# A change to a kernel

A Trainium2 kernel in raw Bass. Each change is traced through the code before it is run; then its result is given, and at the end why.

## The inputs

From the reference program:

~~~python
kernel_name = 'mk_metaformer_d2_conv_nhwc128_r2_1d9582'
~~~

The reference program's inputs, by name, type and shape:

~~~text
x: float32 [1, 128, 128, 64]
L0_conv_mask: float32 [1, 128, 128]
L0_conv_gamma: float32 [64]
L0_conv_beta: float32 [64]
L0_conv_Wq: float32 [64, 128]
L0_conv_Wk: float32 [64, 128]
L0_conv_Wv: float32 [64, 128]
L0_conv_Wb: float32 [64, 4]
L0_conv_Wu: float32 [64, 128]
L0_conv_bu: float32 [128]
L0_conv_Wo: float32 [128, 64]
L0_conv_bo: float32 [64]
L0_ffn_W: float32 [64, 64]
L0_ffn_V: float32 [64, 64]
L0_ffn_gamma: float32 [64]
L0_ffn_beta: float32 [64]
L1_conv_in_w: float32 [256, 64]
L1_conv_conv_w: float32 [128, 4]
L1_conv_conv_b: float32 [128]
L1_conv_x_w: float32 [36, 128]
L1_conv_dt_w: float32 [128, 4]
L1_conv_dt_b: float32 [128]
L1_conv_A_log: float32 [128, 16]
L1_conv_D: float32 [128]
L1_conv_out_w: float32 [64, 128]
L1_ffn_router_w: float32 [64, 8]
L1_ffn_router_b: float32 [8]
L1_ffn_expert_w: float32 [8, 64, 64]
L1_ffn_expert_b: float32 [8, 64]
~~~

## The kernel

This version passes the check below. Parts that the changes do not touch are left out, as marked.

~~~python
import numpy as np
from contextlib import ExitStack
import concourse.bass as bass
from concourse import mybir
F32 = mybir.dt.float32
BF16 = mybir.dt.bfloat16
I32 = mybir.dt.int32
ACT = mybir.ActivationFunctionType
ALU = mybir.AluOpType
AX = mybir.AxisListType
S = 128
Q = 128
D = 64
T = S * Q
GR = 4
# ... lines 16 to 20 left out
def need(eng, sem, count):
    if not (isinstance(count, int) and count <= 0):
        eng.wait_ge(sem, count)
class Chain:
    def __init__(self, eng, sem):
        self.eng, self.sem, self.n = eng, sem, 0
    def __call__(self, ins):
        self.n += 1
        ins.then_inc(self.sem, 1)
# ... lines 30 to 34 left out
class Core:
    def __init__(self, nc, ctx):
        self.nc, self.used = nc, []
        def sb(name, shape, dt=F32):
            return ctx.enter_context(nc.sbuf_tensor(name, shape, dt))
        self.x = sb("x_tok", [Q, S, D])
        self.ident = sb("ident", [128, 128])
        self.one = sb("one_col", [128, 1])
    def sem(self, name):
        self.used.append(self.nc.alloc_semaphore(name=name))
        return self.used[-1]
# ... lines 46 to 49 left out
def identity_stage(nc, c):
    with ExitStack() as ctx:
# ... lines 52 to 55 left out
        def _(pool):
            nc.gpsimd.memset(c.ident[:, :], 0.0).then_inc(blank, 1)
# ... lines 58 to 62 left out
def norm_stage(nc, c, name, var_scale, var_add, evacuate, halves=1, twice=False, load=None, more_loads=None,
               more_sets=None, before=None, use=None, keep=None):
    CR, RING = 8, 4
# ... lines 66 to 70 left out
    with ExitStack() as ctx:
        def sb(n, shape):
            return ctx.enter_context(nc.sbuf_tensor(name + n, shape, F32))
# ... lines 74 to 78 left out
        ps = ctx.enter_context(nc.psum_tensor(name + "_ps", [128, RING, GT], F32))
        sem = lambda n: c.sem(name + n)
        summed, centred, squared, spread, rooted, inverted, scaled, turned, taken, set_, more = (
            sem("_" + n) for n in ("summed", "centred", "squared", "spread", "rooted", "inverted", "scaled", "turned",
                                   "taken", "set", "more"))
        loaded = [sem("_loaded%d" % j) for j in range(RING)] if load is not None else None
# ... lines 85 to 90 left out
        def run(eng, step):
            def body(i, has):
                for j in range(RING):
                    step(i, i * RING + j, j, has(j))
            body(0, lambda j: lambda lag: lag <= j)
            body(1, lambda j: lambda lag: lag <= RING + j)
            with eng.Fori(2, NCH // RING) as i:
                body(i, lambda j: lambda lag: True)
            for d in range(LAGS):
                step(None, NCH + d, d, lambda lag: LAGS >= lag > d)
# ... lines 101 to 119 left out
        def _(dve):
            def step(i, k, j, has):
# ... lines 122 to 126 left out
                if has(2):
                    dve.wait_ge(rooted, k - 1)
                    need(dve, scaled, k - 2 - RING + 1)
                    nc.vector.reciprocal(std[:, (j - 2) % RING, :], std[:, (j - 2) % RING, :]).then_inc(inverted, 1)
# ... lines 131 to 141 left out
        def _(act):
            def step(i, k, j, has):
# ... lines 144 to 147 left out
                if has(1):
# ... lines 149 to 151 left out
                    nc.scalar.activation(std[:, b, :], squares[:, b, :], ACT.Sqrt, bias=add[:, :],
                                         scale=var_scale / D).then_inc(rooted, 1)
# ... lines 154 to 165 left out
        def _(pool):
            def step(i, k, j, has):
                if has(2):
# ... lines 169 to 175 left out
                    nc.gpsimd.tensor_tensor(out[:, b, :, 0:wide, :], src.to_broadcast(shape) if twice else src, rstd,
                                            ALU.mult).then_inc(scaled, 1)
# ... lines 178 to 181 left out
            if more_sets is not None:
                pool.wait_ge(scaled, NCH)
                pool.wait_ge(set_, (2 if wide == 1 else 1) + more_sets(set_))
        @block.tensor
        def _(pe):
            def step(i, k, j, has):
                if has(2):
                    slot = (j - 2) % RING
                    pe.wait_ge(scaled, k - 1)
                    for b in range(GPC):
                        need(pe, taken, (k - 2) * GPC + b - RING + 1)
                        bank = ps[:, ((j - 2) * GPC + b) % RING, :]
                        for r in range(GR):
                            ins = nc.tensor.transpose(bank[:, r * Q:(r + 1) * Q],
                                                      out[:, slot, b * GR + r, :, :].rearrange("q a d -> q (a d)"),
                                                      c.ident[:, :])
                        ins.then_inc(turned, 1)
# ... lines 199 to 208 left out
def attention_stage(nc, c, A, x_in):
    with ExitStack() as ctx:
        def sb(name, shape, dt=F32):
            return ctx.enter_context(nc.sbuf_tensor(name, shape, dt))
# ... lines 213 to 253 left out
        with ExitStack() as bctx:
# ... lines 255 to 268 left out
            pb = bctx.enter_context(nc.sbuf_tensor("at_pb", [Q, HEADS, S], F32))
            psb = bctx.enter_context(nc.psum_tensor("at_psb", [128, HEADS, 128], F32))
# ... lines 271 to 275 left out
            def _(pe):
# ... lines 277 to 280 left out
                for h in range(HEADS):
                    ins = nc.tensor.transpose(psb[:, h, :], pb[:, h, :], c.ident[:, :])
                ins.then_inc(turned, 1)
            @block.scalar
            def _(act):
                act.wait_ge(paired, S)
                nc.scalar.copy(pb[:, :, :], pairs[:, :, :].rearrange("v q h -> v h q")).then_inc(copied, 1)
# ... lines 288 to 313 left out
def attention_rows(nc, c, xT, xg, wq, wk, wvu, wo, bo_all, maskT, bias):
    with ExitStack() as ctx:
        def sb(name, shape, dt=F32):
            return ctx.enter_context(nc.sbuf_tensor(name, shape, dt))
# ... lines 318 to 320 left out
        gate = sb("ar_gate", [128, GR, 128])
# ... lines 322 to 330 left out
        ps_p = ctx.enter_context(nc.psum_tensor("ar_psp", [128, GT], F32))
        ps_v = ctx.enter_context(nc.psum_tensor("ar_psv", [128, 512], F32))
        ps_t = ctx.enter_context(nc.psum_tensor("ar_pst", [128, 512], F32))
# ... lines 334 to 339 left out
        sem = lambda n: c.sem("ar_" + n)
# ... lines 341 to 360 left out
        def _(pe):
            def project(g, k, which, pair):
# ... lines 363 to 376 left out
            def turn(r, j):
                pe.wait_ge(exped, r + 1)
                need(pe, e_taken, r)
                for h in range(HEADS):
                    ins = nc.tensor.transpose(ps_t[:, h * 128:(h + 1) * 128], ex[:, j % 2, h, :], c.ident[:, :])
                ins.then_inc(e_turned, 1)
            def attend(r, j):
# ... lines 384 to 387 left out
                for h in range(HEADS):
                    ins = nc.tensor.matmul(o_v[:, h, :], lhsT=exT[:, j % 2, h * 128:(h + 1) * 128],
                                           rhs=va[:, j, h, :], start=True, stop=True)
                ins.then_inc(o_made, 1)
            def turn_output(r, j):
                pe.wait_ge(scaled, r + 1)
                need(pe, o_taken, r)
                nc.tensor.transpose(o_t, og2[:, j % 2, :], c.ident[:, :]).then_inc(o_turned, 1)
# ... lines 396 to 419 left out
        def _(dve):
# ... lines 421 to 441 left out
            def normalise(r, j):
# ... lines 443 to 446 left out
                nc.vector.tensor_tensor(og2[:, b, :].rearrange("p (h c) -> p h c", h=HEADS),
                                        og[:, b, :].rearrange("p (h c) -> p h c", h=HEADS),
                                        rs[:, b, :].rearrange("p (h a) -> p h a", a=1).to_broadcast([128, HEADS, HC]),
                                        ALU.mult).then_inc(scaled, 1)
# ... lines 451 to 484 left out
        def _(act):
            def take(g, k, which):
                act.wait_ge(g_proj, 2 * g + which + 1)
                need(act, scored, GR * (g - 1))
                if which == 0:
                    for h in range(HEADS):
                        p = slice(HC * h, HC * (h + 1))
                        ins = nc.scalar.activation(qd[p, k, :, h, :], ps_p[p, :].rearrange("p (j v) -> p j v", j=GR),
                                                   ACT.Copy, scale=SCALE)
                else:
                    ins = nc.scalar.copy(kT[:, k, :], ps_p[:, :])
                ins.then_inc(g_taken, 1)
            def values(r, j):
                act.wait_ge(vu_made, r + 1)
                need(act, o_made, r - 3)
                nc.scalar.copy(va[:, j, :, 0:HC], ps_v[:, 0:128].rearrange("p (h c) -> p h c", h=HEADS)).then_inc(v_taken, 1)
                need(act, gated, r - 3)
                nc.scalar.activation(gate[:, j, :], ps_v[:, 128:256], ACT.Tanh, scale=0.5).then_inc(g_made, 1)
            def take_turned(r, j):
                act.wait_ge(e_turned, r + 1)
                need(act, o_made, r - 1)
                nc.scalar.copy(exT[:, j % 2, :], ps_t[:, :]).then_inc(e_taken, 1)
            def take_output(r, j):
                act.wait_ge(o_turned, r + 1)
                need(act, y_made, r - 1)
                nc.scalar.copy(ogT[:, j % 2, :], o_t).then_inc(o_taken, 1)
            def exponentiate(r, j):
                act.wait_ge(shifted, r + 1)
                need(act, e_turned, r - 1)
                nc.scalar.activation(ex[:, j % 2, :, :], sc[:, j, :, :], ACT.Exp).then_inc(exped, 1)
# ... lines 515 to 529 left out
def recurrence_stage(nc, c, W, V, gamma, beta):
# ... lines 531 to 534 left out
    with ExitStack() as ctx:
        def sb(name, shape, dt=F32):
            return ctx.enter_context(nc.sbuf_tensor(name, shape, dt))
# ... lines 538 to 554 left out
        with ExitStack() as bctx:
# ... lines 556 to 558 left out
            ps = bctx.enter_context(nc.psum_tensor("rn_psw", [128, 2, 512], F32))
# ... lines 560 to 589 left out
            def _(pe):
                pe.wait_ge(loaded, 128)
                nc.tensor.transpose(pt[:, 0:128], wd[:, :], c.ident[:, :])
                nc.tensor.transpose(pt[:, 128:256], vd[:, :], c.ident[:, :]).then_inc(turned, 1)
# ... lines 594 to 605 left out
                nc.tensor.transpose(pt[:, 0:128], wd[:, :], c.ident[:, :]).then_inc(turned, 1)
# ... lines 607 to 637 left out
        with ExitStack() as sctx:
# ... lines 639 to 656 left out
            def _(pe):
# ... lines 658 to 662 left out
                drive(pe, 0, 0, first=True).then_inc(summed, 1)
# ... lines 664 to 682 left out
                nc.tensor.transpose(pf[0:1, 0:128], worst[:, :], c.ident[:, :]).then_inc(worst_turned, 1)
# ... lines 684 to 743 left out
        with ExitStack() as octx:
            ring = octx.enter_context(nc.sbuf_tensor("rn_ring", [128, 2, GR, Q], F32))
            ps = octx.enter_context(nc.psum_tensor("rn_pso", [128, 2, GR, 2, D], F32))
# ... lines 747 to 750 left out
            cs = Q // L * GR
            @block.scalar
            def _(act):
                def group(g, k):
                    need(act, turned, g - 1)
                    nc.scalar.copy(ring[:, k, :, :].rearrange("p b (c j) -> p (b c) j", j=L),
# ... lines 757 to 763 left out
            def _(pe):
                def group(g, k):
                    pe.wait_ge(copied, g + 1)
                    need(pe, added, 2 * (g - 1))
                    for j in range(GR):
                        ins = nc.tensor.transpose(ps[:, k, j, :, :].rearrange("p a d -> p (a d)"),
                                                  ring[:, k, j, :], c.ident[:, :])
                    ins.then_inc(turned, 1)
# ... lines 772 to 781 left out
                        dve.wait_ge(turned, g + 1)
                        for half in range(2):
                            rows = c.x[:, bass.ds(g * GR + half * (S // 2), GR), :]
                            nc.vector.tensor_tensor(rows, rows, ps[:, k, :, half, :], ALU.add).then_inc(added, 1)
                dve.wait_ge(added, 2 * groups)
INNER, STATES, RANK, TAPS = 128, 16, 4, 4
# ... lines 788 to 801 stand in the diff
            return ctx.enter_context(nc.sbuf_tensor(name, shape, dt))
        k = dict(
            taps=sb("ss_taps", [128, 2, 2, INNER]),
            z=sb("ss_wz", [D, INNER]), bc=sb("ss_wbc", [INNER, BCW]), dt=sb("ss_wdt", [INNER, INNER]),
            out=sb("ss_wout", [INNER, D]), cb=sb("ss_cb", [INNER, 1]), db=sb("ss_db", [INNER, 1]),
            dd=sb("ss_D", [INNER, 1]), dg=sb("ss_dg", [INNER, INNER]), A=sb("ss_A", [INNER, STATES]),
            sel=sb("ss_sel", [3 * STATES, STATES], BF16))
        zero = sb("ss_zero", [D, PAD + 1])
        with ExitStack() as wctx:
            def wsb(name, shape, dt=F32):
                return wctx.enter_context(nc.sbuf_tensor(name, shape, dt))
            inx, inz = wsb("sw_inx", [INNER, D]), wsb("sw_inz", [INNER, D])
            cw, xw, dtw = wsb("sw_cw", [INNER, TAPS]), wsb("sw_xw", [RANK + BCW, INNER]), wsb("sw_dtw", [RANK, INNER])
            al, ow = wsb("sw_al", [INNER, STATES]), wsb("sw_ow", [D, INNER])
            tp = wsb("sw_tp", [INNER, 2, 2, 2, D])
            ps = wctx.enter_context(nc.psum_tensor("sw_ps", [128, 4, 512], F32))
            sem = lambda s: c.sem("sw_" + s)
            loaded, cleared, scaled, turned, copied, exped = (sem(s) for s in ("loaded", "cleared", "scaled",
# ... lines 820 to 822 left out
            def _(sp):
                n = 0
                with nc.allow_non_contiguous_dma(reason="512 weights"):
                    for dst, src in ((inx[:, :], W["in_w"][0:INNER, :]), (inz[:, :], W["in_w"][INNER:2 * INNER, :]),
# ... lines 827 to 835 left out
            def _(pool):
# ... lines 837 to 839 left out
                for part, at in enumerate((0, STATES, 2 * STATES)):
                    nc.gpsimd.affine_select(out=k["sel"][:, :], in_=k["sel"][:, :], compare_op=ALU.not_equal,
                                            fill=1.0, base=-at, pattern=[[-1, STATES]],
# ... lines 843 to 845 left out
            def _(act):
                act.wait_ge(loaded, 160)
                nc.scalar.activation(al[:, :], al[:, :], ACT.Exp).then_inc(exped, 1)
            @block.vector
            def _(dve):
                dve.wait_ge(loaded, 160)
                order = (((3, 2), (1, 0)), ((2, 3), (0, 1)))
                for way in range(2):
                    for pair in range(2):
                        for half in range(2):
                            tap = order[way][pair][half]
                            nc.vector.tensor_scalar(tp[:, way, pair, half, :], inx[:, :], cw[:, tap:tap + 1], None,
                                                    ALU.mult).then_inc(scaled, 1)
# ... lines 859 to 867 left out
                nc.vector.tensor_copy(k["bc"][:, :], ps[:, 1, 256 + RANK:256 + RANK + BCW]).then_inc(copied, 1)
                nc.vector.tensor_copy(k["dt"][:, :], ps[:, 2, 0:128]).then_inc(copied, 1)
                nc.vector.tensor_scalar(k["dg"][:, :], c.ident[:, :], k["dd"][:, :], None, ALU.mult).then_inc(copied, 1)
                dve.wait_ge(copied, 10)
            @block.tensor
            def _(pe):
                pe.wait_ge(scaled, 8)
                for way in range(2):
                    for pair in range(2):
                        nc.tensor.transpose(ps[:, 0, (2 * way + pair) * 128:(2 * way + pair + 1) * 128],
                                            tp[:, way, pair, :, :].rearrange("p a d -> p (a d)"), c.ident[:, :])
                nc.tensor.transpose(ps[0:D, 1, 0:128], inz[:, :], c.ident[:, :])
                nc.tensor.transpose(ps[:, 1, 128:128 + D], ow[:, :], c.ident[0:D, 0:D])
                nc.tensor.transpose(ps[:, 1, 256:256 + RANK + BCW], xw[:, :], c.ident[0:RANK + BCW, 0:RANK + BCW])
                nc.tensor.matmul(ps[:, 2, 0:128], lhsT=xw[0:RANK, :], rhs=dtw[:, :], start=True,
                                 stop=True).then_inc(turned, 1)
        with ExitStack() as nctx:
            SLOTS = 4
            turned_n = nctx.enter_context(nc.sbuf_tensor("ss_turned", [D, SLOTS, GT], F32))
            kept = [c.sem("ss_kept%d" % j) for j in range(SLOTS)]
            edged = c.sem("ss_edged")
            def evacuate(g, ps, slot, turn):
                need(nc.scalar, kept[slot], turn if isinstance(turn, int) and turn <= 0 else 16 * turn)
                return nc.scalar.copy(turned_n[:, slot, :], ps[0:D, :])
            def keep(sp, taken):
                with nc.allow_non_contiguous_dma(reason="the zeros beside the first and the last token"):
                    for at in (0, T + PAD + 1):
                        sp.dma_start(nd[:, at:at + PAD + 1 - (at > 0)], zero[:, 0:PAD + 1 - (at > 0)]).then_inc(edged, 16)
                for g in range(NG):
                    sp.wait_ge(taken, g + 1)
                    sp.dma_start(nd[:, PAD + 1 + g * GT:PAD + 1 + (g + 1) * GT],
                                 turned_n[:, g % SLOTS, :]).then_inc(kept[g % SLOTS], 16)
                sp.wait_ge(edged, 32)
                for j in range(SLOTS):
                    sp.wait_ge(kept[j], 16 * (NG // SLOTS))
            norm_stage(nc, c, "ss_n", 1.0, 1e-6, evacuate, keep=keep)
        for way in range(2):
            scan_direction(nc, c, nd, k, way, y_scratch, rows[way], split[way])
def scan_direction(nc, c, nd, k, way, y_scratch, rows, split):
# ... lines 907 to 913 stand in the diff
        def sem(name):
            return c.sem(N + name)
        ns = sb("n", [128, 2, TC + 2 * PAD])
        xc, dt, dtx = sb("xc", [128, 2, TC]), sb("dt", [128, 2, TC]), sb("dtx", [128, 2, TC])
        bcs = sb("bcs", [3 * STATES, 2, TC], BF16)
        brow = sb("brow", [BCW, TC])
        flat, rest = sb("flat", [128, FLAT]), sb("rest", [128, FLAT])
        parts = sb("parts", [128, 3, FLAT], BF16)
# ... lines 922 to 931 stand in the diff
        bank = lambda name: ctx.enter_context(nc.psum_tensor(N + name, [128, TC], F32))
        p_u = [bank("pu0"), bank("pu1")]
        p_y, p_p = bank("py"), bank("pp")
        b_made, v_injected, g_injected, v_decayed, g_decayed, scanned, kept, read, summed, half_summed = (
            sem(s) for s in ("b_made", "v_inj", "g_inj", "v_dec", "g_dec", "scanned", "kept", "read", "summed",
                             "half_summed"))
        (conv, conv_taken, z_made, z_copied, z_taken, dt_made, relu_made, abs_made, e_made, u_made, log_made, lost_made,
         sum_made, dt_summed, dt_done, dtx_done, bc_made, y_taken, y_joined, y_gated, projected,
         x_done, y_stored, y_loaded, zeroed) = (
            sem(s) for s in ("conv", "conv_t", "z", "z_c", "z_t", "dt", "relu", "abs", "e", "u", "log", "lost",
                             "sum", "dt_s", "dt_d", "dtx", "bc", "y_t", "y_j", "y_g",
# ... lines 943 to 952 stand in the diff
            return (n, par, s) if s < U else (n + 1, 1 - par, s - U)
# ... lines 954 to 961 stand in the diff
                    unit(n, par, s, first, last)
                    for at, step in prepare:
                        if at == s and not last:
                            step(n + 1, 1 - par)
                    for at, step in tail:
                        if at == s and not first:
                            step(n - 1, 1 - par, last)
                    for at, step in own:
                        if at == s:
                            step(n, par, last)
            for _, step in prepare:
                step(0, 0)
            chunk(0, 0, first=True)
            chunk(1, 1)
            with eng.Fori(1, NC // 2 - 1) as i:
                chunk(2 * i, 0)
                chunk(2 * i + 1, 1)
            chunk(NC - 2, 0)
            chunk(NC - 1, 1, last=True)
        @block.tensor
# ... lines 982 to 991 stand in the diff
                        ins.then_inc(z_made, 1)
                return step
# ... lines 994 to 1001 stand in the diff
                        at = PAD + off + hf.start
                        ins = nc.tensor.matmul(p_p[:, hf], lhsT=k["taps"][:, way, pair, :],
                                               rhs=ns[:, par, at:at + HALF], start=(pair == 0), stop=(pair == 1))
                    if hf.start:
                        ins.then_inc(conv, 1)
# ... lines 1007 to 1013 stand in the diff
                    if hf.start:
                        ins.then_inc(dt_made, 1)
                return step
            def in_out(hf):
                def step(m, par):
                    pe.wait_ge(conv_taken, m + 1)
                    ins = nc.tensor.matmul(p_p[0:BCW, hf], lhsT=k["bc"][:, :], rhs=xc[:, par, hf], start=True, stop=True)
# ... lines 1021 to 1026 stand in the diff
                need(pe, scanned, n * U + s - 1)
                for hf in halves:
                    ins = nc.tensor.matmul(p_u[s % 2][:, hf],
                                           lhsT=k["sel"][:, s:s + 1].to_broadcast([3 * STATES, 128]),
                                           rhs=bcs[:, par, hf], start=True, stop=True)
                ins.then_inc(b_made, 1)
            def total(n, par, s):
                if s == 0:
                    if back:
                        need(pe, y_gated, n)
                        pe.wait_ge(y_loaded, 16 * (n + 1))
                        for hf in halves:
                            ins = nc.tensor.matmul(p_y[:, hf], lhsT=c.ident[:, :], rhs=yf[:, hf], start=True, stop=False)
                        ins.then_inc(y_joined, 1)
                    else:
                        need(pe, y_taken, 2 * n)
                    for hf in halves:
                        nc.tensor.matmul(p_y[:, hf], lhsT=k["dg"][:, :], rhs=xc[:, par, hf], start=not back, stop=False)
                pe.wait_ge(read, n * U + s + 1)
                for hf in halves:
                    ins = nc.tensor.matmul(p_y[:, hf], lhsT=c.ident[:, :], rhs=hc[:, s % RING, hf],
                                           start=False, stop=(s == U - 1))
                    if s == U - 1 and not hf.start:
                        ins.then_inc(half_summed, 1)
# ... lines 1051 to 1058 stand in the diff
                    ins = nc.tensor.matmul(p_p[:, j * D:(j + 1) * D], lhsT=yo[:, j * Q:(j + 1) * Q],
                                           rhs=k["out"][:, :], start=True, stop=True)
                ins.then_inc(projected, 1)
            def unit(n, par, s, first, last):
                if first and s == 0 and s in BY_V:
                    spread_b(0, 0, 0)
# ... lines 1065 to 1079 stand in the diff
                total(NC - 1, 1, s)
            if back:
                project(NC - 1, 1, True)
        @block.scalar
        def _(act):
            def take_z(m, par, last):
                act.wait_ge(z_made, m + 1)
                need(act, y_gated, m - 1)
                nc.scalar.copy(zs[:, par, :], p_p[:, :]).then_inc(z_copied, 1)
            def silu_x(m, par):
                act.wait_ge(conv, m + 1)
                need(act, summed, U * (m - 2) + 1)
                need(act, dtx_done, m - 1)
                nc.scalar.activation(xc[:, par, :], p_p[:, :], ACT.Silu, bias=k["cb"][:, :]).then_inc(conv_taken, 1)
            def silu_z(m, par, last):
                act.wait_ge(z_copied, m + 1)
                nc.scalar.activation(zs[:, par, :], zs[:, par, :], ACT.Silu).then_inc(z_taken, 1)
            def exp_log_tables(*_):
                nc.scalar.preload_act_table_set("natural_log_exp_and_others")
            def softplus_relu(m, par):
                act.wait_ge(dt_made, m + 1)
                need(act, dt_summed, m)
                nc.scalar.activation(tc[:, :], p_p[:, :], ACT.Relu, bias=k["db"][:, :]).then_inc(relu_made, 1)
            def softplus_abs(m, par):
                need(act, lost_made, m)
                nc.scalar.activation(ta[:, :], p_p[:, :], ACT.Abs, bias=k["db"][:, :]).then_inc(abs_made, 1)
            def softplus_exp(m, par):
                act.wait_ge(abs_made, m + 1)
                act.wait_ge(relu_made, m + 1)
                nc.scalar.activation(p_p[:, :], ta[:, :], ACT.Exp, scale=-1.0).then_inc(e_made, 1)
            def softplus_one(m, par):
                act.wait_ge(e_made, m + 1)
                nc.scalar.activation(ta[:, :], p_p[:, :], ACT.Identity, bias=c.one[:, :]).then_inc(u_made, 1)
            def softplus_log(m, par):
                act.wait_ge(u_made, m + 1)
                need(act, sum_made, m)
# ... lines 1116 to 1122 stand in the diff
                act.wait_ge(bc_made, m + 1)
                need(act, r_stored, 16 * m)
# ... lines 1125 to 1130 stand in the diff
                src = rows[bass.ds(m, 1), 0:STATES, :].rearrange("a r (b t) -> (a r b) t", t=FLAT)
                nc.scalar.dma_start(flat[:, :], src).then_inc(f_loaded, 16)
            def part_high(m, par):
                act.wait_ge(f_loaded, 16 * (m + 1))
                need(act, p_stored, 16 * m)
                nc.scalar.copy(parts[:, 0, :], flat[:, :]).then_inc(high, 1)
            def part_middle(m, par):
                act.wait_ge(remained, m + 1)
                nc.scalar.copy(parts[:, 1, :], rest[:, :]).then_inc(middle, 1)
            def store_parts(m, par):
                act.wait_ge(lowest, m + 1)
                dst = split[bass.ds(m, 1), :, :, :].rearrange("a k s (b t) -> (a s b) k t", t=FLAT)
                nc.scalar.dma_start(dst, parts[:, :, :]).then_inc(p_stored, 16)
            def load_parts(m, par):
                act.wait_ge(p_stored, 16 * (m + 1))
                need(act, b_made, NV * (m - 1))
# ... lines 1147 to 1165 stand in the diff
                nc.scalar.copy(yo[:, halves[0]], p_y[:, halves[0]]).then_inc(y_taken, 1)
                act.wait_ge(summed, U * (m + 1))
# ... lines 1168 to 1193 stand in the diff
                take_y(NC - 1, 1, True)
        @block.gpsimd
        def _(pool):
            def linear_and_log(m, par):
                pool.wait_ge(relu_made, m + 1)
                pool.wait_ge(log_made, m + 1)
# ... lines 1200 to 1204 left out
                nc.gpsimd.tensor_tensor(rest[:, :], flat[:, :], parts[:, 0, :], ALU.subtract).then_inc(remained, 1)
            def part_low(m, par):
                pool.wait_ge(middle, m + 1)
                pool.wait_ge(remained, m + 1)
                nc.gpsimd.tensor_tensor(parts[:, 2, :], rest[:, :], parts[:, 1, :], ALU.subtract).then_inc(lowest, 1)
            def inject(n, par, s):
# ... lines 1211 to 1219 stand in the diff
                pool.wait_ge(scanned, n * U + s + 1)
                need(pool, summed, n * U + s + 1 - RING)
                nc.gpsimd.tensor_tensor(hc[:, s % RING, :], h[:, s % RING, :], cc[:, s % C_RING, :],
                                        ALU.mult).then_inc(read, 1)
            def unit(n, par, s, first, last):
                if first and s == 0:
                    for j in range(INJECT_AHEAD):
                        if j in BY_G:
                            inject(0, 0, j)
                m, mpar, ms = after(n, par, s + INJECT_AHEAD)
                if ms in BY_G and not (last and s + INJECT_AHEAD >= U):
                    inject(m, mpar, ms)
                if s:
                    read_c(n, s - 1)
                elif not first:
                    read_c(n - 1, U - 1)
            nc.gpsimd.memset(state[:, :], 0.0).then_inc(zeroed, 1)
            run(pool, unit, [(7, part_rest), (9, linear_and_log), (10, part_low)])
            read_c(NC - 1, U - 1)
        @block.vector
        def _(dve):
            def lost(m, par):
                dve.wait_ge(u_made, m + 1)
                dve.wait_ge(e_made, m + 1)
                nc.vector.scalar_tensor_tensor(out=p_p[:, :], in0=ta[:, :], scalar=1.0, in1=p_p[:, :],
                                               op0=ALU.subtract, op1=ALU.subtract).then_inc(lost_made, 1)
            def step_sum(m, par):
                dve.wait_ge(sum_made, m + 1)
                dve.wait_ge(lost_made, m + 1)
                nc.vector.tensor_tensor(p_p[:, :], tc[:, :], p_p[:, :], ALU.subtract).then_inc(dt_summed, 1)
            def dt_x(m, par):
                dve.wait_ge(dt_done, m + 1)
                need(dve, v_injected, NV * (m - 1))
                need(dve, g_injected, NG_ * (m - 1))
                nc.vector.tensor_tensor(dtx[:, par, :], p_p[:, :], xc[:, par, :], ALU.mult).then_inc(dtx_done, 1)
            def gate(m, par, last):
                need(dve, projected, m)
                dve.wait_ge(z_taken, m + 1)
                dve.wait_ge(summed, U * (m + 1))
                nc.vector.tensor_tensor(yo[:, :], p_y[:, :], zs[:, par, :], ALU.mult).then_inc(y_gated, 1)
            def add_x(m, par, last):
                dve.wait_ge(projected, m + 1)
                rows = TC // Q
                xr = c.x[:, bass.ds(m * -rows + (NC - 1) * rows, rows), :]
                nc.vector.tensor_tensor(xr, xr, p_p[:, 0:rows * D].rearrange("p (r d) -> p r d", d=D),
                                        ALU.add).then_inc(x_done, 1)
            def inject(n, par, s):
                if s == BY_V[0]:
                    dve.wait_ge(dtx_done, n + 1)
                dve.wait_ge(b_made, n * NV + BY_V.index(s) + 1)
                nc.vector.tensor_tensor(p_u[s % 2][:, :], p_u[s % 2][:, :], dtx[:, par, :],
                                        ALU.mult).then_inc(v_injected, 1)
            def unit(n, par, s, first, last):
                if first and s == 0 and s in BY_V:
# ... lines 1274 to 1285 stand in the diff
                    dve.wait_ge(g_injected, n * NG_ + r + 1)
                    dve.wait_ge(g_decayed, n * NG_ + r + 1)
                    decays, inputs = p_u[s % 2][:, :], dbx[:, r % B_RING, :]
                nc.vector.tensor_tensor_scan(out=flow(h[:, s % RING, :]), data0=flow(decays), data1=flow(inputs),
                                             initial=state[:, s:s + 1], op0=ALU.mult, op1=ALU.add).then_inc(scanned, 1)
                m, mpar, ms = after(n, par, s + 1)
                if ms in BY_V and not (last and s == U - 1):
# ... lines 1293 to 1299 stand in the diff
        @block.sync
        def _(sp):
            def load_n(m):
                if m >= 2:
                    sp.wait_ge(conv, m - 1)
                    if back:
                        sp.wait_ge(z_made, m - 1)
                W_ = TC + 2 * PAD
# ... lines 1308 to 1310 left out
            def spread_row(dst, m, row, spread):
                src = rows[m, row, :].rearrange("(a t) -> a t", a=1).to_broadcast([128, TC])
                sp.dma_start(dst, src).then_inc(spread, 16)
            def spread_c(n, s):
                if s == 0:
                    sp.wait_ge(r_stored, 16 * (n + 1))
                need(sp, read, n * U + s + 1 - C_RING)
                spread_row(cc[:, s % C_RING, :], n, STATES + s, c_spread[s % C_RING])
            def spread_b(n, s):
# ... lines 1320 to 1327 stand in the diff
            def load_y(n):
                need(sp, y_joined, n)
                sp.dma_start(yf[:, :], y_scratch[:, base(n):base(n) + TC]).then_inc(y_loaded, 16)
            def chunk(n, first=False, last=False):
                for s in range(U):
                    if s == 8 and not first and not back:
                        store_y(n - 1)
                    if s == 10 and back and not last:
                        load_y(n + 1)
                    m, _, ms = after(n, 0, s + 4)
                    if ms in BY_G and m < NC:
                        spread_b(m, ms)
                    spread_c(n, s)
                    if s == 11 and n + 2 < NC:
# ... lines 1342 to 1344 left out
            if back:
                load_y(0)
            for s in range(4):
                if s in BY_G:
                    spread_b(0, s)
            chunk(0, first=True)
            for n in range(1, NC - 1):
                chunk(n)
            chunk(NC - 1, last=True)
            if not back:
                store_y(NC - 1)
                sp.wait_ge(y_stored, 16 * NC)
EXPERTS = 8
def experts_stage(nc, c, W, out):
    SLOTS = 4
    with ExitStack() as ctx:
        def sb(name, shape, dt=F32):
            return ctx.enter_context(nc.sbuf_tensor(name, shape, dt))
# ... lines 1363 to 1365 left out
        wt = sb("ex_wt", [Q, S, EXPERTS])
# ... lines 1367 to 1374 left out
        routes = rctx.enter_context(nc.psum_tensor("er_ps", [Q, S, EXPERTS], F32))
# ... lines 1376 to 1410 left out
        def rsb(name, shape):
            return rctx.enter_context(nc.sbuf_tensor(name, shape, F32))
# ... lines 1413 to 1417 left out
        sem = lambda n: c.sem("er_" + n)
# ... lines 1419 to 1435 left out
        def _(act):
            act.wait_ge(shifted, 1)
            nc.scalar.activation(e[:, :, :], p[:, :, :], ACT.Exp).then_inc(exped, 1)
# ... lines 1439 to 1466 left out
        with ExitStack() as ectx:
            hw = ectx.enter_context(nc.sbuf_tensor("ee_hw", [Q, GR, 1 + EXPERTS, D], F32))
            ps = ectx.enter_context(nc.psum_tensor("ee_ps", [Q, GR, EXPERTS, D], F32))
# ... lines 1470 to 1492 left out
            def _(act):
                def carry(g):
                    for j in range(GR):
                        r = g * GR + j
                        need(act, summed, r - GR + 1)
                        nc.scalar.copy(hw[:, j, 0:1, :], c.x[:, bass.ds(r, 1), :]).then_inc(carried, 1)
# ... lines 1499 to 1580 left out
~~~

## The check

Each version is built for the chip and then run in the instruction-level simulator with its race detector on. The run must end, and the outputs must be finite and agree with the reference within bounds. A version can fail by a data race, a semaphore race, a deadlock, NaN or inf, wrong values, a read of memory that it has not written, or a refusal by the build. The simulator fills memory that was never written with NaN and refuses most reads of bytes that still belong to an earlier tile.

## Change 1, to the kernel above

~~~diff
--- before.py
+++ after.py
@@ -788,14 +788,17 @@
 TC = 1024
 HALF = TC // 2
 RING = 4
-C_RING, B_RING, DECAY_RING = 4, 3, 5
-DECAY_AHEAD, INJECT_AHEAD, LAG_SUM = 3, 2, 4
-BY_G = (2, 5, 7, 10, 13, 15)
-BY_V = tuple(s for s in range(16) if s not in BY_G)
+C_RING, B_RING, DECAY_RING, TURN_RING = 4, 3, 5, 2
+DECAY_AHEAD, INJECT_AHEAD, SCALE_AHEAD, LAG_SUM = 3, 2, 3, 4
+BY_V = (1, 5, 8, 14)
+BY_A = (2, 3, 4, 7, 9, 10, 12, 13, 15)
+BY_D = tuple(sorted(BY_V + BY_A))
+BY_G = tuple(s for s in range(STATES) if s not in BY_D)
 NC = T // TC
 PAD = 4
 BCW = 2 * STATES
 FLAT = STATES * TC // 128
+BLOCKS = TC // Q
 def state_space_stage(nc, c, W, y_scratch, rows, nd, split):
     with ExitStack() as ctx:
         def sb(name, shape, dt=F32):
@@ -907,7 +910,8 @@
     back = way == 1
     N = "sb_" if back else "sf_"
     U = STATES
-    NV, NG_ = len(BY_V), len(BY_G)
+    NV, NG_, NA, ND = len(BY_V), len(BY_G), len(BY_A), len(BY_D)
+    PAIRS = U // 2
     with ExitStack() as ctx:
         def sb(name, shape, dt=F32):
             return ctx.enter_context(nc.sbuf_tensor(N + name, shape, dt))
@@ -922,10 +926,12 @@
         h, hc = sb("h", [128, RING, TC]), sb("hc", [128, RING, TC])
         cc = sb("cc", [128, C_RING, TC])
         dA = sb("dA", [128, DECAY_RING, TC])
-        bb, dbx = sb("bb", [128, B_RING, TC]), sb("dbx", [128, B_RING, TC])
+        bb, dbx = sb("bb", [128, TC]), sb("dbx", [128, B_RING, TC])
         ta, tb, tc = (sb(s, [128, TC]) for s in ("ta", "tb", "tc"))
         state = sb("state", [128, STATES])
         yo = sb("yo", [128, TC])
+        bT, dtxT = sb("bT", [128, 2, BLOCKS, STATES]), sb("dtxT", [128, BLOCKS, INNER])
+        sT = sb("sT", [128, TURN_RING, BLOCKS, INNER])
         if back:
             zs = sb("zs", [128, 2, TC])
             yf = sb("yf", [128, TC])
@@ -943,10 +949,12 @@
                              "proj", "x_d", "y_st", "y_ld", "zero"))
         r_copied, r_stored, f_loaded, high, remained, middle, lowest, p_stored = (
             sem(s) for s in ("r_copied", "r_stored", "f_loaded", "high", "remained", "middle", "lowest", "p_stored"))
+        bt_made, bt_taken, x_turned, xt_taken, scaled, turned_in = (
+            sem(s) for s in ("bt_made", "bt_taken", "x_turned", "xt_taken", "scaled", "turned_in"))
         p_loaded = [sem("p_loaded%d" % j) for j in range(2)]
         n_loaded = [sem("n_loaded%d" % j) for j in range(2)]
         c_spread = [sem("c_spread%d" % j) for j in range(C_RING)]
-        b_spread = [sem("b_spread%d" % j) for j in range(B_RING)]
+        b_spread = sem("b_spread")
         block = ctx.enter_context(nc.Block())
         halves = [slice(0, HALF), slice(HALF, TC)]
         def after(n, par, s):
@@ -954,8 +962,10 @@
         def base(n):
             return n * -TC + (NC - 1) * TC if back else n * TC
         def past(order, n, s, ring):
-            r = order.index(s) - ring
-            return n * U + order[r] + 1 if r >= 0 else (n - 1) * U + order[r + len(order)] + 1
+            r = order.index(s)
+            if r >= ring:
+                return n * U + order[r - ring] + 1
+            return (n - 1) * U + order[max(q for q in range(len(order)) if q % ring == r % ring)] + 1
         def run(eng, unit, prepare=(), tail=(), own=()):
             def chunk(n, par, first=False, last=False):
                 for s in range(U):
@@ -982,10 +992,9 @@
         def _(pe):
             def gate_in(hf):
                 def step(m, par, last):
-                    pe.wait_ge(r_copied, NC if last else m + 2)
+                    pe.wait_ge(bt_taken, NC if last else m + 2)
                     if last:
-                        pe.wait_ge(dt_done, NC)
-                        pe.wait_ge(dtx_done, NC)
+                        pe.wait_ge(xt_taken, NC)
                     ins = nc.tensor.matmul(p_p[:, hf], lhsT=k["z"][:, :],
                                            rhs=ns[0:D, par, PAD + hf.start:PAD + hf.stop], start=True, stop=True)
                     if hf.start:
@@ -994,8 +1003,7 @@
             def convolve(hf):
                 def step(m, par):
                     pe.wait_ge(n_loaded[par], 16 * (m + 2 - par))
-                    need(pe, dt_done, m)
-                    need(pe, dtx_done, m)
+                    need(pe, xt_taken, m)
                     if back:
                         need(pe, x_done, m - 2)
                     for pair, off in enumerate((1, 3) if back else (0, -2)):
@@ -1007,7 +1015,7 @@
                 return step
             def step_size(hf):
                 def step(m, par):
-                    pe.wait_ge(r_copied, m + 1)
+                    pe.wait_ge(bt_taken, m + 1)
                     if back:
                         need(pe, z_copied, m)
                     ins = nc.tensor.matmul(p_p[:, hf], lhsT=k["dt"][:, :], rhs=xc[:, par, hf], start=True, stop=True)
@@ -1021,6 +1029,24 @@
                     if hf.start:
                         ins.then_inc(bc_made, 1)
                 return step
+            def columns_b(m, par):
+                pe.wait_ge(r_copied, m + 1)
+                for j in range(BLOCKS):
+                    ins = nc.tensor.matmul(p_p[:, j * STATES:(j + 1) * STATES], lhsT=xc[:, par, j * Q:(j + 1) * Q],
+                                           rhs=k["bc"][:, 0:STATES], start=True, stop=True)
+                ins.then_inc(bt_made, 1)
+            def turn_x(m, par):
+                pe.wait_ge(dtx_done, m + 1)
+                for j in range(BLOCKS):
+                    ins = nc.tensor.transpose(p_p[:, j * Q:(j + 1) * Q], dtx[:, par, j * Q:(j + 1) * Q], c.ident[:, :])
+                ins.then_inc(x_turned, 1)
+            def turn_in(n, par, s):
+                r = BY_A.index(s)
+                pe.wait_ge(scaled, n * NA + r + 1)
+                need(pe, scanned, n * U + s - 1)
+                for j in range(BLOCKS):
+                    ins = nc.tensor.transpose(p_u[s % 2][:, j * Q:(j + 1) * Q], sT[:, (par * NA + r) % TURN_RING, j, :], c.ident[:, :])
+                ins.then_inc(turned_in, 1)
             def spread_b(n, par, s):
                 if s == BY_V[0]:
                     pe.wait_ge(p_loaded[par], 8 * (n + 2 - par))
@@ -1051,8 +1077,7 @@
                 ins.then_inc(summed, 1)
             def project(m, par, last):
                 pe.wait_ge(y_gated, m + 1)
-                pe.wait_ge(dt_done, NC if last else m + 3)
-                pe.wait_ge(dtx_done, NC if last else m + 3)
+                pe.wait_ge(xt_taken, NC if last else m + 3)
                 pe.wait_ge(z_copied, NC if last else m + 2)
                 need(pe, x_done, m)
                 for j in range(TC // Q):
@@ -1065,15 +1090,17 @@
                 m, mpar, ms = after(n, par, s + 1)
                 if ms in BY_V and not (last and s == U - 1):
                     spread_b(m, mpar, ms)
+                if ms in BY_A and not (last and s == U - 1):
+                    turn_in(m, mpar, ms)
                 if s >= LAG_SUM:
                     total(n, par, s - LAG_SUM)
                 elif not first:
                     total(n - 1, 1 - par, s - LAG_SUM + U)
             a, b = halves
             prepare = [(0, convolve(a)), (0, convolve(b)), (2, in_out(a)), (3, in_out(b)),
-                       (5, step_size(a)), (6, step_size(b))]
+                       (4, columns_b), (6, step_size(a)), (6, step_size(b)), (13, turn_x)]
             if back:
-                run(pe, unit, prepare, [(13, project)], [(4, gate_in(a)), (4, gate_in(b))])
+                run(pe, unit, prepare, [(14, project)], [(5, gate_in(a)), (5, gate_in(b))])
             else:
                 run(pe, unit, prepare)
             for s in range(U - LAG_SUM, U):
@@ -1116,7 +1143,7 @@
                 nc.scalar.activation(tb[:, :], ta[:, :], ACT.Ln).then_inc(log_made, 1)
             def take_dt(m, par):
                 act.wait_ge(dt_summed, m + 1)
-                need(act, v_decayed, NV * (m - 1))
+                need(act, v_decayed, ND * (m - 1))
                 need(act, g_decayed, NG_ * (m - 1))
                 nc.scalar.copy(dt[:, par, :], p_p[:, :]).then_inc(dt_done, 1)
             def bc_rows(m, par):
@@ -1125,6 +1152,23 @@
                 nc.scalar.copy(brow[:, :], p_p[0:BCW, :]).then_inc(r_copied, 1)
                 act.wait_ge(r_copied, m + 1)
                 nc.scalar.dma_start(rows[bass.ds(m, 1), :, :].rearrange("a r t -> (a r) t"), brow[:, :]).then_inc(r_stored, 16)
+            def take_columns_b(m, par):
+                act.wait_ge(bt_made, m + 1)
+                nc.scalar.copy(bT[:, par, :, :].rearrange("p j s -> p (j s)"), p_p[:, 0:BLOCKS * STATES]).then_inc(bt_taken, 1)
+            def take_turned_x(m, par):
+                act.wait_ge(x_turned, m + 1)
+                need(act, scaled, NA * m)
+                nc.scalar.copy(dtxT[:, :, :].rearrange("p j d -> p (j d)"), p_p[:, :]).then_inc(xt_taken, 1)
+            def scale(n, par, s):
+                r = BY_A.index(s)
+                if r == 0:
+                    act.wait_ge(bt_taken, n + 1)
+                    act.wait_ge(xt_taken, n + 1)
+                need(act, turned_in, n * NA + r + 1 - TURN_RING)
+                for j in range(BLOCKS):
+                    ins = nc.scalar.activation(sT[:, (par * NA + r) % TURN_RING, j, :], dtxT[:, j, :], ACT.Copy,
+                                               scale=bT[:, par, j, s:s + 1])
+                ins.then_inc(scaled, 1)
             def load_flat(m, par):
                 act.wait_ge(r_stored, 16 * (m + 1))
                 need(act, remained, m)
@@ -1147,19 +1191,19 @@
                 src = split[bass.ds(m, 1), :, :, :].rearrange("a k s t -> (a k s) t")
                 nc.scalar.dma_start(bcs[:, par, :], src).then_inc(p_loaded[par], 16)
             def decay_v(n, par, s):
-                if s == BY_V[0]:
+                if s == BY_D[0]:
                     act.wait_ge(dt_done, n + 1)
-                need(act, scanned, past(BY_V, n, s, DECAY_RING))
-                nc.scalar.activation(dA[:, BY_V.index(s) % DECAY_RING, :], dt[:, par, :], ACT.Exp,
+                need(act, scanned, past(BY_D, n, s, DECAY_RING))
+                nc.scalar.activation(dA[:, BY_D.index(s) % DECAY_RING, :], dt[:, par, :], ACT.Exp,
                                      scale=k["A"][:, s:s + 1]).then_inc(v_decayed, 1)
             def decay_g(n, par, s):
                 need(act, scanned, n * U + s - 1)
                 nc.scalar.activation(p_u[s % 2][:, :], dt[:, par, :], ACT.Exp,
                                      scale=k["A"][:, s:s + 1]).then_inc(g_decayed, 1)
             def keep(n, s):
-                act.wait_ge(scanned, n * U + s + 1)
+                act.wait_ge(scanned, n * U + s + 2)
                 e = 0 if back else TC - 1
-                nc.scalar.copy(state[:, s:s + 1], h[:, s % RING, e:e + 1]).then_inc(kept, 1)
+                nc.scalar.copy(state[:, s:s + 2], h[:, s % RING:s % RING + 2, e]).then_inc(kept, 1)
             def take_y(m, par, last):
                 need(act, y_stored, 16 * m)
                 act.wait_ge(half_summed, m + 1)
@@ -1168,26 +1212,34 @@
                 nc.scalar.copy(yo[:, halves[1]], p_y[:, halves[1]]).then_inc(y_taken, 1)
             def unit(n, par, s, first, last):
                 if first and s == 0:
+                    if s in BY_G:
+                        decay_g(0, 0, s)
                     for j in range(DECAY_AHEAD):
-                        if j in BY_V:
+                        if j in BY_D:
                             decay_v(0, 0, j)
+                    for j in range(SCALE_AHEAD):
+                        if j in BY_A:
+                            scale(0, 0, j)
                 m, mpar, ms = after(n, par, s + 1)
                 if ms in BY_G and not (last and s == U - 1):
                     decay_g(m, mpar, ms)
                 m, mpar, ms = after(n, par, s + DECAY_AHEAD)
-                if ms in BY_V and not (last and s + DECAY_AHEAD >= U):
+                if ms in BY_D and not (last and s + DECAY_AHEAD >= U):
                     decay_v(m, mpar, ms)
-                if s >= 2:
-                    keep(n, s - 2)
-                elif not first:
-                    keep(n - 1, s - 2 + U)
+                m, mpar, ms = after(n, par, s + SCALE_AHEAD)
+                if ms in BY_A and not (last and s + SCALE_AHEAD >= U):
+                    scale(m, mpar, ms)
+                if s % 2 and s >= 3:
+                    keep(n, s - 3)
+                elif s % 2 and not first:
+                    keep(n - 1, s - 3 + U)
             act.wait_ge(zeroed, 1)
-            prepare = [(1, silu_x), (4, bc_rows), (5, load_flat), (6, part_high), (7, softplus_relu), (7, softplus_abs),
-                       (8, softplus_exp), (8, softplus_one), (8, softplus_log), (9, part_middle), (11, store_parts),
-                       (11, take_dt), (12, load_parts)]
+            prepare = [(1, silu_x), (4, bc_rows), (5, load_flat), (5, take_columns_b), (6, part_high), (7, softplus_relu),
+                       (7, softplus_abs), (8, softplus_exp), (8, softplus_one), (8, softplus_log), (9, part_middle),
+                       (11, take_dt), (12, store_parts), (14, take_turned_x), (14, load_parts)]
             exp_log_tables()
             if back:
-                run(act, unit, prepare, [(1, silu_z)], [(1, exp_log_tables), (5, take_z)])
+                run(act, unit, prepare, [(1, silu_z)], [(1, exp_log_tables), (6, take_z)])
                 silu_z(NC - 1, 1, True)
             else:
                 run(act, unit, prepare[:1] + [(1, exp_log_tables)] + prepare[1:], [(LAG_SUM - 1, take_y)])
@@ -1211,9 +1263,9 @@
                 r = BY_G.index(s)
                 if r == 0:
                     pool.wait_ge(dtx_done, n + 1)
-                pool.wait_ge(b_spread[r % B_RING], 16 * (n * (NG_ // B_RING) + r // B_RING + 1))
+                pool.wait_ge(b_spread, 16 * (n * NG_ + r + 1))
                 need(pool, scanned, past(BY_G, n, s, B_RING))
-                nc.gpsimd.tensor_tensor(dbx[:, r % B_RING, :], dtx[:, par, :], bb[:, r % B_RING, :],
+                nc.gpsimd.tensor_tensor(dbx[:, r % B_RING, :], dtx[:, par, :], bb[:, :],
                                         ALU.mult).then_inc(g_injected, 1)
             def read_c(n, s):
                 pool.wait_ge(c_spread[s % C_RING], 16 * (n * (U // C_RING) + s // C_RING + 1))
@@ -1274,12 +1326,16 @@
                     inject(0, 0, 0)
                 u = n * U + s
                 flow = lambda t: t[:, ::-1] if back else t[:, :]
-                need(dve, kept, u + 1 - RING)
+                if s % 2 == 0:
+                    need(dve, kept, n * PAIRS + (s - RING) // 2 + 1)
                 need(dve, read, u + 1 - RING)
-                if s in BY_V:
-                    r = BY_V.index(s)
-                    dve.wait_ge(v_decayed, n * NV + r + 1)
-                    dve.wait_ge(v_injected, n * NV + r + 1)
+                if s in BY_D:
+                    r = BY_D.index(s)
+                    dve.wait_ge(v_decayed, n * ND + r + 1)
+                    if s in BY_A:
+                        dve.wait_ge(turned_in, n * NA + BY_A.index(s) + 1)
+                    else:
+                        dve.wait_ge(v_injected, n * NV + BY_V.index(s) + 1)
                     decays, inputs = dA[:, r % DECAY_RING, :], p_u[s % 2][:, :]
                 else:
                     r = BY_G.index(s)
@@ -1293,7 +1349,7 @@
                     inject(m, mpar, ms)
             dve.wait_ge(zeroed, 1)
             run(dve, unit, [(9, lost), (10, step_sum), (12, dt_x)],
-                [(LAG_SUM - 1, gate), (14, add_x)] if back else [])
+                [(LAG_SUM - 1, gate), (15, add_x)] if back else [])
             if back:
                 gate(NC - 1, 1, True)
                 add_x(NC - 1, 1, True)
@@ -1320,8 +1376,8 @@
                 r = BY_G.index(s)
                 if r == 0:
                     sp.wait_ge(r_stored, 16 * (n + 1))
-                need(sp, g_injected, n * NG_ + r + 1 - B_RING)
-                spread_row(bb[:, r % B_RING, :], n, s, b_spread[r % B_RING])
+                need(sp, g_injected, n * NG_ + r)
+                spread_row(bb[:, :], n, s, b_spread)
             def store_y(n):
                 sp.wait_ge(y_taken, 2 * n + 2)
                 sp.dma_start(y_scratch[:, base(n):base(n) + TC], yo[:, :]).then_inc(y_stored, 16)
~~~

### Trace

1. Hunks in order.
- Constants: BY_V (4 states), new BY_A (9), BY_D (their union, 13), BY_G = (0, 6, 11), TURN_RING 2, SCALE_AHEAD 3.
- Counts NV 4, NG_ 3, NA 9, ND 13, PAIRS 8.
- SBUF: `bb` falls to one slot; `bT`, `dtxT`, `sT` arrive.
- Six semaphores arrive; `b_spread` becomes one. `past` is rewritten for orders that the ring does not divide.
- PE: gate_in, convolve, step_size and project wait on bt_taken or xt_taken; columns_b, turn_x, turn_in are new; steps move.
- ACT: take_columns_b, take_turned_x, scale; decay_v over BY_D; keep in pairs; schedule moves.
- Pool, DVE, SP: single-slot b_spread, pair-wise kept, a turned_in wait, add_x at 15.

2. Does `past` give the right slot owner? BY_D = 1,2,3,4,5,7,8,9,10,12,13,14,15; slots r%5 restart at 0 each chunk. For r=0 the last earlier owner is q=10 (state 13), r=1 q=11, r=2 q=12, r=3 q=8, r=4 q=9. The `max(...)` yields exactly these, and n=0 gives at most -16+16=0, which `need` skips. BY_G with ring 3 gives q=r of the chunk before.

3. Is `sT` indexed consistently? The slot is (par*9+r)%2, and n has parity par, so it equals (9n+r)%2. scale waits turned_in 9n+r-1, which means that index 9n+r-2, the former owner, has been turned. turn_in waits scaled 9n+r+1. Eight activations or transposes carry one increment on the last: the Trainium skill's PSUM and TensorE pages say ScalarE's queue is strict FIFO and matmuls complete in program order.

4. The p_p chain for chunk m: in_out, bc_rows (r_copied), columns_b waits `r_copied, m + 1`, take_columns_b (bt_taken). With back, gate_in(m-1) waits bt_taken m+1, take_z gives z_copied m, and step_size waits both. Then dt_made, softplus, dt_done; dt_x waits dt_done and reads p_p; turn_x waits dtx_done, so both readers of the step size have finished. take_turned_x gives xt_taken. project(m-2) waits `xt_taken ... m + 3` of its own index, which is m+1 here. convolve(m+1) waits xt_taken m+1 and x_done m-1, hence add_x(m-2) is done. In the last chunk gate_in has no x_done wait in view, but turn_in before it waits on scanned from scans that DVE issues after add_x(NC-3). No bank conflict is left.

5. Shapes. columns_b: lhsT [128 inner, 128 tokens], rhs [128,16], out [128 tokens,16]; eight blocks fill 128 columns, each start and stop, so cleared bits hurt nothing. turn_x gives [tokens, inner]. scale multiplies by `bT[:, par, j, s:s + 1]`, one value per token partition, which an ACTIVATE accepts as a pointer operand. turn_in returns [inner, tokens] in p_u. The product is B times dtx, as injected elsewhere. Columns 0:STATES match rows 0:STATES, which are B.

6. Question: state 0 is now in BY_G, and decay_g has no dt_done wait. Does ACT read `dt` unordered after its own take_dt? In steady state decay_v(n+1,1), issued at unit 14, waits `dt_done, n + 1` of its chunk, before decay_g(n+1,0) at unit 15. In chunk 0 decay_g(0,0,0) stands before the decay_v loop. However, the prologue ran take_turned_x after take_dt; its `act.wait_ge(x_turned, m + 1)` follows turn_x, which waits dtx_done, and dt_x waits dt_done. So the first read of dt is ordered.

7. Are dtxT and bT overwritten early? take_turned_x(n+1) runs at step 14 with `need(act, scaled, NA * m)`, 9(n+1); the last scale, state 15, is issued at unit 12. scale(n+1,2) comes at unit 15 and waits xt_taken at r=0. bT has two parities; its readers of m-2 finished before take_turned_x(m-1). dtx[par] is rewritten by dt_x(m) long after turn_x(m-2), through xt_taken and convolve.

8. keep in pairs. At unit 3 keep(0) waits scanned 16n+2; at unit 15 keep(12) waits 16n+14; at the next unit 1 keep(14) waits 16n+16. Slots are s%4 in {0,2}, so `s % RING + 2` stays at most 4. DVE at s=4 waits kept 8n+1, at s=0 8n-1, at s=14 8n+6; odd s inherits. For n=0, s=0 the count -1 is skipped. The state for chunk n, s=14 needs 8n, which is below 8n+6. State bytes are not overwritten before both scans read them. A memset behind `zeroed` supplies the first.

9. p_u. PE spread_b, PE turn_in and ACT decay_g all wait scanned n*U+s-1, meaning the scan of s-2, the previous user of that pair of banks, has finished. At s=0 that is state 14 of the previous chunk. DVE's scan reads after turned_in, v_injected or g_decayed. Holds.

10. Single `bb`. SP waits g_injected 3n+r before each spread, so one DMA is in flight, and the pool wait 16(3n+r+1) can be met only by the full count. Prologue: spread_b(0,0). At s=2 state 6, at s=7 state 11, at s=12 state 0 of the next chunk, all after the earlier inject.

11. Deadlock? Tight places, chunk n. PE 4 waits ACT 4, which waits PE 3. PE 5 gate_in waits ACT 5 take_columns_b, which waits PE 4; before it ACT unit 5's decay_g(6) needs scan 4, whose transpose is at PE unit 3. PE 6 waits take_z at ACT 6, which waits PE 5. ACT unit 9 scale(12) needs turned state 9 at PE unit 8. ACT unit 12 scale(15) needs state 12 at PE unit 11. PE 13 turn_x waits DVE 12; ACT 14 waits PE 13; the V broadcast of 14 precedes turn_x on PE. ACT unit 14 decay_v(n+1,1) needs scan 13, transposed at PE unit 12. ACT unit 0 scale(3) needs state 15 turned at PE unit 14, ahead of project. ACT unit 1 scale(4) needs state 2 at PE unit 1. In the prologue PE turn_x follows DVE dt_x; the list orders agree. No cycle.

12. Space, backward direction, bytes per partition. ns 8256; xc, dt, dtx 24576; bcs 4096; brow 4096; flat, rest 1024; parts 768; h, hc 32768; cc 16384; dA 20480; bb 4096; dbx 12288; ta, tb, tc 12288; state 64; yo 4096; bT 1024; dtxT 4096; sT 8192; zs, yf 12288: 170880. x_tok 32768, ident and one 516, stage weights about 4100: about 208264. The skill gives about 208 KiB, 212992, so some 4700 remain; the growth is 13312-8192=5120. Allocations in left-out lines are not visible. PSUM stays at eight banks. Semaphores grow by 4 per direction; their release is in unseen lines.

13. Weighing: no fault was found. The riskiest new access is the first decay_g's read of dt, closed by `act.wait_ge(x_turned, m + 1)`. Space, with a thin margin, is the remaining doubt. Forecast: the version should pass.

Verdict before the run: it passes the check (chance of passing: 84 in 100).

### Result

The version passed the check. It also gave the right result on a Trainium2 chip.

## Why change 1 passed

A near version failed with a data race:

~~~text
RaceCondition: Single-core race (core 0)
WRITE(sf_sT) without proper synchronization with prior op READ(sf_sT) which is PE instruction #2387, but this WRITE is only synchronized with PE instructions through #2386.
Prior Instruction I-5593 :  PE Matmult wait:S[sf_scanned]>=14 out=[dt.float32@sf_pu1_set:[[1024, 128], [1, 128]]] in=[dt.float32@ident_set:[[128, 128], [1, 128]], dt.float32@sf_sT_set:[[2048, 128], [1, 128]]] start_tensor_calc=True stop_tensor_calc=True is_transpose=True tile_size=(128, 128) tile_position=(0, 0) 
[cut]
~~~

From that version to this one:

~~~diff
--- before.py
+++ after.py
@@ -1041,10 +1041,10 @@
                     ins = nc.tensor.transpose(p_p[:, j * Q:(j + 1) * Q], dtx[:, par, j * Q:(j + 1) * Q], c.ident[:, :])
                 ins.then_inc(x_turned, 1)
-            def turn_in(n, s):
+            def turn_in(n, par, s):
                 r = BY_A.index(s)
                 pe.wait_ge(scaled, n * NA + r + 1)
                 need(pe, scanned, n * U + s - 1)
                 for j in range(BLOCKS):
-                    ins = nc.tensor.transpose(p_u[s % 2][:, j * Q:(j + 1) * Q], sT[:, r % TURN_RING, j, :], c.ident[:, :])
+                    ins = nc.tensor.transpose(p_u[s % 2][:, j * Q:(j + 1) * Q], sT[:, (par * NA + r) % TURN_RING, j, :], c.ident[:, :])
                 ins.then_inc(turned_in, 1)
             def spread_b(n, par, s):
@@ -1092,5 +1092,5 @@
                     spread_b(m, mpar, ms)
                 if ms in BY_A and not (last and s == U - 1):
-                    turn_in(m, ms)
+                    turn_in(m, mpar, ms)
                 if s >= LAG_SUM:
                     total(n, par, s - LAG_SUM)
@@ -1167,5 +1167,5 @@
                 need(act, turned_in, n * NA + r + 1 - TURN_RING)
                 for j in range(BLOCKS):
-                    ins = nc.scalar.activation(sT[:, r % TURN_RING, j, :], dtxT[:, j, :], ACT.Copy,
+                    ins = nc.scalar.activation(sT[:, (par * NA + r) % TURN_RING, j, :], dtxT[:, j, :], ACT.Copy,
                                                scale=bT[:, par, j, s:s + 1])
                 ins.then_inc(scaled, 1)
~~~

The case turns on a rule in the code: a ring wait must cover the last reader of the slot about to be overwritten. It breaks most easily at a chunk boundary, because `NA` is 9, odd, while `TURN_RING` is 2.

`need(act, turned_in, n * NA + r + 1 - TURN_RING)` covers turns up to running index 9n+r-2. With slot `(par * NA + r) % TURN_RING`, equal to (9n+r)%2 since par is the parity of n, that index is the slot's former user.

The near version took `r % TURN_RING`. State 15 of chunk 0 (r=8) used slot 0, and r=0 of chunk 1 used slot 0 again. Its wait was 9+0+1-2 = 8, which covers only index 7, state 13.

The message fits: the unordered read of `sf_sT` is a PE transpose into `sf_pu1` waiting `S[sf_scanned]>=14`. That is n * U + s - 1 with n=0, s=15. The writing instruction is cut off; likely it is the first `scale` activation of chunk 1, state 2. `turn_in` and its call must take `par` so that reader and writer agree.

Whether that race would corrupt data on a chip was not run.

The trace in hindsight. The forecast was right. Step 3 decided it: it reduced the slot to (9n+r)%2 and matched the wait to index 9n+r-2, which is the point the near version breaks. Step 13 ranked the first read of `dt` as riskiest; that read is ordered too, through `dt_x` and `turn_x`.

Recounted: 170880 bytes for the backward direction, about 208264 in all, growth 5120, and four more semaphores per direction.

Step 12 rested in part on left-out lines, for further allocations and for semaphore release; the result settles both doubts, as the version built and ran. The deadlock walk of step 11 is borne out as well.

To carry over. When a ring's index restarts each chunk and the uses per chunk are not a multiple of the ring's depth, check the first uses of the next chunk: the slot must follow the running count that the wait uses, or the wait must cover the slot's true last user.
